# A change to a kernel

A Trainium2 kernel in raw Bass. Each change is traced through the code before it is run; then its result is given, and at the end why.

## The inputs

The reference program's inputs, by name, type and shape:

~~~text
x: float32 [64, 128, 256]
ctx_1024: float32 [64, 128, 256]
mask_Bx1x1xS2_if1: int32 [64, 1, 1, 128]
L0_xattn_W_Q: float32 [16, 256, 16]
L0_xattn_W_K: float32 [16, 256, 16]
L0_xattn_W_V: float32 [16, 256, 16]
L0_xattn_g_w: float32 [256, 256]
L0_xattn_g_b: float32 [256]
L0_xattn_out_w: float32 [256, 256]
L0_xattn_out_b: float32 [256]
L0_ffn_W_r: float32 [256, 256]
L0_ffn_W_k: float32 [256, 256]
L0_ffn_W_v: float32 [256, 256]
L0_ffn_mu_r: float32 [256]
L0_ffn_mu_k: float32 [256]
L1_xattn_Wq: float32 [256, 256]
L1_xattn_bq: float32 [256]
L1_xattn_Wk: float32 [256, 256]
L1_xattn_bk: float32 [256]
L1_xattn_Wv: float32 [256, 256]
L1_xattn_bv: float32 [256]
L1_xattn_Wo: float32 [256, 256]
L1_xattn_bo: float32 [256]
L1_ffn_w_gate: int32 [768, 256]
L1_ffn_w_up: int32 [768, 256]
L1_ffn_w_down: int32 [256, 768]
~~~

## The kernel

This version passes the check below. Parts that the changes do not touch are left out, as marked.

~~~python
from contextlib import ExitStack
import concourse.bass as bass
from concourse import mybir
P = 128
SEQ = 64
GS = 2
NG = SEQ // GS
D = 256
NC = D // P
H = 16
HD = D // H
HP = 2 * HD
PAIRS = H // 2
QUADS = H // 4
HID = 768
NHC = HID // P
EPS = 1e-5
NEWTON = 3
NEG = -1e9
F32 = mybir.dt.float32
F32R = mybir.dt.float32r
BF16 = mybir.dt.bfloat16
I32 = mybir.dt.int32
ALU = mybir.AluOpType
# ... lines 25 to 31 stand in the diff
if len(AB_ITEMS) % 2 or len(CD_ITEMS) % 2:
    raise ValueError("each ring bank has the same number of items in every iteration")
class Signal:
    def __init__(self, sem, per):
        self.sem, self.per = sem, per
    def wait(self, eng, it, count=None):
        eng.wait_ge(self.sem, it * self.per + (self.per if count is None else count))
    def wait_prev(self, eng, it, count=None):
        if isinstance(it, int) and it == 0:
            return
        eng.wait_ge(self.sem, (it - 1) * self.per + (self.per if count is None else count))
class Ring:
# ... lines 44 to 49 left out
    def claim(self, pe, it, name):
        b, k = self.where[name]
        if isinstance(it, int) and it * self.per + k == 0:
            return self.banks[b]
        pe.wait_ge(self.drained[b], it * self.per + k)
        return self.banks[b]
    def wait(self, eng, it, name):
        b, k = self.where[name]
        eng.wait_ge(self.filled[b], it * self.per + k + 1)
        return self.banks[b]
    def done(self, eng, it, name):
        b, k = self.where[name]
        eng.wait_ge(self.drained[b], it * self.per + k + 1)
    def fill(self, ins, name):
        ins.then_inc(self.filled[self.where[name][0]], 1)
    def drain(self, ins, name):
        ins.then_inc(self.drained[self.where[name][0]], 1)
def build(nc, io):
    ctx = ExitStack()
    with ctx:
# ... lines 70 to 75 left out
        names = ["a_q", "a_q_rot", "a_k", "a_k_rot", "a_v", "a_gate", "a_out",
                 "b_r", "b_k", "b_v", "c_q", "c_k", "c_v", "c_out"]
# ... lines 78 to 80 left out
        W["d_down"] = (sb("d_down_hi", [P, NHC, D], F32R), sb("d_down_lo", [P, NHC, D], F32R))
        decay = sb("decay", [P, H, P])
        rope = sb("rope", [P, 4, P])
        ident = sb("ident", [P, P])
        ident_bf = sb("ident_bf", [P, P], BF16)
        sel = sb("sel", [P, PAIRS + 1, P], BF16)
        bias = sb("bias", [P, 4, D])
        cols = sb("cols", [P, 10])
# ... lines 89 to 96 left out
        COL = {"mu_r": 0, "mu_k": 2, "bq": 4, "bk": 6, "even": 8, "odd": 9}
# ... lines 98 to 107 left out
                self.rstd = sb(f"{n}_rstd", [P, GS])
        class Chain:
            def __init__(self, n):
                self.x_hi = sb(f"{n}_x_hi", [P, NC, GS * P], F32R)
                self.x_lo = sb(f"{n}_x_lo", [P, NC, GS * P], F32R)
                self.t1 = sb(f"{n}_t1", [P, 2 * D])
                self.t2 = sb(f"{n}_t2", [P, 2 * D])
                self.qk = sb(f"{n}_qk", [P, 2, 2 * D])
                self.qv_hi = sb(f"{n}_qv_hi", [P, NC, GS, 2, P], F32R)
# ... lines 117 to 122 stand in the diff
                self.xb = sb(f"{n}_xb", [P, GS, D])
                self.norm = Norm(n)
                self.ring = [psum(f"{n}_ring{i}", [P, 512]) for i in range(2)]
                self.o = psum(f"{n}_o", [P, QUADS, GS, P])
        AB, CD = Chain("ab"), Chain("cd")
        A0 = Norm("a0")
        sg = sb("sg", [P, GS, D])
        x2 = sb("x2", [P, GS, D])
        xs = sb("xs", [P, NC, GS, P + 1])
# ... lines 132 to 138 left out
        mx = sb("mx", [P, PAIRS, GS, 2])
# ... lines 140 to 143 left out
        r_ab = Ring(AB.ring, [sem("ab_filled0"), sem("ab_filled1")], [sem("ab_drained0"), sem("ab_drained1")], AB_ITEMS)
        r_cd = Ring(CD.ring, [sem("cd_filled0"), sem("cd_filled1")], [sem("cd_drained0"), sem("cd_drained1")], CD_ITEMS)
        def signals(**per):
            return {n: Signal(sem(n), k) for n, k in per.items()}
        S = signals(
            x_in=16, ctx_in=16, a_stats=2, a_aggr=2, a_small=2, a_rstd=1, a_xhat=2, a_x_hi=1, a_c_hi=1,
            a_th=1, a_sg=1, a_xb=1, a_qk=2, a_qv_hi=2, a_qv_lo=2, a_k_hi=1, a_k_lo=1,
            a_pv=PAIRS, a_osb=2, a_sq=2, a_ssq=2, a_gvar=1, a_ghalf=1,
# ... lines 152 to 156 left out
            c_part0=NC, c_part1=NC, c_pv=PAIRS, c_osb=2, c_rz=2, c_y_hi=1,
            d_stats=2, d_aggr=2, d_small=2, d_rstd=1, d_xhat=2, d_x_hi=1,
            d_th=NHC, d_a=NHC, d_h_hi=NHC, d_h_lo=NHC, d_down=NHC, d_x4=1, out_done=16,
# ... lines 160 to 175 left out
        stage = [AB.qk[:].rearrange("p a n -> p (a n)"), CD.qk[:].rearrange("p a n -> p (a n)")]
# ... lines 177 to 179 left out
        for n, (hi, lo) in W.items():
            src = io[n].rearrange("(c p) n -> p c n", p=P)
            if n in names:
                parts.append((n, flat(hi), flat(lo), src))
            else:
                for c in range(hi.shape[1]):
                    parts.append((n, hi[:, c, :], lo[:, c, :], src[:, c:c + 1, :]))
# ... lines 187 to 189 left out
        def seqs(u):
            return slice(GS * u, GS * u + GS) if isinstance(u, int) else bass.ds(GS * u, GS)
        @block.sync
        def _(sp):
            for dst, src in ((decay[:], io["decay"]), (rope[:], io["rope"]), (ident[:], io["ident"]),
                             (cols[:, COL["even"]:COL["odd"] + 1], io["parity"]),
                             (cols[:, 0:2], io["mu_r"].rearrange("(c p) -> p c", p=P)),
                             (cols[:, 2:4], io["mu_k"].rearrange("(c p) -> p c", p=P)),
                             (cols[:, 4:6], io["bq"].rearrange("(c p) -> p c", p=P)),
                             (cols[:, 6:8], io["bk"].rearrange("(c p) -> p c", p=P)),
# ... lines 200 to 203 left out
                             (CD.t1[0:SEQ, 0:P].bitcast(I32), io["mask"].rearrange("b i j k -> b (i j k)")),
                             (flat(AB.p)[:, 0:PAIRS * P], io["sel"][:, 0:PAIRS * P]),
                             (CD.t2[:, 0:P], io["sel"][:, PAIRS * P:(PAIRS + 1) * P])):
                sp.dma_start(dst, src, allow_slow_non_contiguous=True).then_inc(load, 16)
# ... lines 208 to 213 left out
            def loads(u):
# ... lines 215 to 217 left out
                if not (isinstance(u, int) and u == 0):
# ... lines 219 to 223 left out
            def store(j):
                S["d_x4"].wait(sp, j)
# ... lines 226 to 239 left out
        def _(pe):
# ... lines 241 to 243 left out
            def channel_major(ring, it, item, n, x_hi, x_lo, width=NC, base=0, out=None):
                bank = ring.claim(pe, it, item) if out is None else out
                ins = None
                for m in range(width):
                    dst = bank[:, m * 256:(m + 1) * 256]
                    k = 0
                    for c in range(NC):
                        w_hi, w_lo = wterms(n, c, slice(base + m * P, base + (m + 1) * P))
                        for w, x in ((w_hi, x_hi), (w_lo, x_hi), (w_hi, x_lo)):
                            ins = pe.matmul(dst, w, x[:, c, :], start=(k == 0), stop=(k == 3 * NC - 1))
                            k += 1
                return ins
            def token_major(bank, n, x_hi, x_lo, chunks=NC):
                ins = None
                for s in range(GS):
                    dst = bank[:, s * D:(s + 1) * D]
                    k = 0
                    for c in range(chunks):
                        w_hi, w_lo = wterms(n, c, slice(0, D))
                        xh, xl = x_hi[:, c, s * P:(s + 1) * P], x_lo[:, c, s * P:(s + 1) * P]
                        for x, w in ((xh, w_hi), (xl, w_hi), (xh, w_lo)):
                            ins = pe.matmul(dst, x, w, start=(k == 0), stop=(k == 3 * chunks - 1))
                            k += 1
                return ins
            def transposes(bank, src):
                ins = None
                for c in range(NC):
                    for s in range(GS):
                        o = (c * GS + s) * P
                        ins = pe.transpose(bank[:, o:o + P], src[:, s * D + c * P:s * D + (c + 1) * P], ident[:])
                return ins
            def scores(ch, bank, p, add_max):
                c, g = p // 4, p % 4
                r = slice(32 * g, 32 * g + 32)
                ins = None
                for s in range(GS):
                    dst = bank[:, s * 256:(s + 1) * 256]
                    t = slice(s * P, (s + 1) * P)
                    q_h = ch.qv_hi[r, c, s, :, :].rearrange("p a q -> p (a q)")
                    q_l = ch.qv_lo[r, c, s, :, :].rearrange("p a q -> p (a q)")
                    terms = ((ch.k_hi[r, c, t], q_h), (ch.k_lo[r, c, t], q_h), (ch.k_hi[r, c, t], q_l))
                    for i, (k, q) in enumerate(terms):
                        ins = pe.matmul(dst, k, q, start=(i == 0), stop=(i == 2 and not add_max))
                    if add_max:
                        ins = pe.matmul(dst, sel[:, p, :], m_T[:, s, :, :].rearrange("r a q -> r (a q)"),
                                        start=False, stop=True)
                return ins
            def attend(ch, p):
                ins = None
                for s in range(GS):
                    for par in range(2):
                        h = 2 * p + par
                        j, quad = h % 4, h // 4
                        ins = pe.matmul(ch.o[32 * j:32 * j + 32, quad, s, :], ch.v[:, s, h, :],
                                        ch.p[:, p % 2, s, par, :], start=True, stop=True, skip_group_check=True,
                                        tile_position=(0, 32 * j))
                return ins
# ... lines 301 to 309 stand in the diff
                S["ctx_in"].wait(pe, u)
                r_ab.fill(transposes(bank, cin[:].rearrange("p s c -> p (s c)")), "ctx_T")
            def x_T(u):
                bank = r_ab.claim(pe, u, "x_T")
                S["a_xhat"].wait(pe, u)
                r_ab.fill(transposes(bank, sg[:].rearrange("p s c -> p (s c)")), "x_T")
            def a_v(u):
                bank = r_ab.claim(pe, u, "v")
                r_ab.done(pe, u, "ctx_T")
                r_ab.fill(token_major(bank, "a_v", c_hi, c_lo), "v")
            def a_gate(u):
                bank = r_ab.claim(pe, u, "gate")
                r_ab.fill(token_major(bank, "a_gate", AB.x_hi, AB.x_lo), "gate")
# ... lines 323 to 326 left out
            def a_score(u, p):
                bank = r_ab.claim(pe, u, f"score{p}")
# ... lines 329 to 333 left out
                r_ab.fill(scores(AB, bank, p, False), f"score{p}")
            def a_attend(u, p):
                r_ab.done(pe, u, f"score{p}")
# ... lines 337 to 339 left out
                if p == PAIRS // 2:
                    S["a_osb"].wait_prev(pe, u, 2)
                attend(AB, p).then_inc(S["a_pv"].sem, 1)
# ... lines 343 to 346 left out
            def a_y_T(u):
                bank = r_ab.claim(pe, u, "y_T")
                S["a_yg"].wait(pe, u)
                r_ab.fill(transposes(bank, AB.t2[:]), "y_T")
            def a_out(u):
                bank = r_ab.claim(pe, u, "out")
                r_ab.done(pe, u, "y_T")
                r_ab.fill(token_major(bank, "a_out", AB.y[:, 0], AB.y[:, 1]), "out")
            def x1_T(u):
                bank = r_ab.claim(pe, u, "x1_T")
                S["b_xhat"].wait(pe, u)
                r_ab.fill(transposes(bank, AB.t1[:]), "x1_T")
            def b_recept(u):
                bank = r_ab.claim(pe, u, "recept")
                S["b_xr_hi"].wait(pe, u)
                S["b_xr_lo"].wait(pe, u)
                r_ab.fill(token_major(bank, "b_r", AB.x_hi, AB.x_lo), "recept")
            def b_key(u):
                S["b_xk_hi"].wait(pe, u)
                S["b_xk_lo"].wait(pe, u)
                r_ab.fill(channel_major(r_ab, u, "key", "b_k", AB.k_hi, AB.k_lo), "key")
            def b_mix(u):
                bank = r_ab.claim(pe, u, "mix")
                S["b_k2_hi"].wait(pe, u)
                S["b_k2_lo"].wait(pe, u)
                r_ab.fill(token_major(bank, "b_v", AB.y[:, 0], AB.y[:, 1]), "mix")
            def c_k(u):
                r_ab.fill(channel_major(r_ab, u, "c_k", "c_k", c_hi, c_lo), "c_k")
            def c_v(u):
                bank = r_ab.claim(pe, u, "c_v")
                r_ab.fill(token_major(bank, "c_v", c_hi, c_lo), "c_v")
            def c_x_T(j):
                bank = r_cd.claim(pe, j, "x_T")
                S["c_xhat"].wait(pe, j)
                r_cd.fill(transposes(bank, CD.qk[:, 0, :]), "x_T")
# ... lines 382 to 384 left out
            def c_rough(j, p):
                bank = r_cd.claim(pe, j, f"rough{p}")
                if p == 0:
                    S["c_q_hi"].wait(pe, j)
                    S["c_kv"].wait(pe, j)
                    S["c_mask"].wait(pe, j)
                c, g = p // 4, p % 4
                r = slice(32 * g, 32 * g + 32)
                ins = None
                for s in range(GS):
                    dst = bank[:, s * 256:(s + 1) * 256]
                    kv = CD.y[r, :, :, :].rearrange("p v c (s k) -> p v c s k", s=GS)[:, :, c, s, :]
                    pe.matmul(dst, q_hi[r, c, s * P:(s + 1) * P], kv, start=True, stop=False)
                    ins = pe.matmul(dst, sel[:, PAIRS, :], mask_add[:, s * P:(s + 1) * P].rearrange("r (o k) -> r o k", o=1)
                                    .broadcast_to([P, 2, P]), start=False, stop=True)
                r_cd.fill(ins, f"rough{p}")
            def c_max_T(j):
                bank = r_cd.claim(pe, j, "max_T")
                S["c_part1"].wait(pe, j)
                bf = bank[:].bitcast(BF16)
                for s in range(GS):
                    for par in range(2):
                        o = (s * 2 + par) * P
                        ins = pe.transpose(bf[:, o:o + P],
                                           mx_parts[:, s, par, :, :].rearrange("q a b -> q (a b)"), ident_bf[:])
                r_cd.fill(ins, "max_T")
            def c_score(j, p):
                bank = r_cd.claim(pe, j, f"score{p}")
# ... lines 413 to 418 left out
                r_cd.fill(scores(CD, bank, p, True), f"score{p}")
            def c_attend(j, p):
                r_cd.done(pe, j, f"score{p}")
                if p == 0:
                    r_ab.done(pe, j, "c_v")
                    S["d_x4"].wait_prev(pe, j)
                if p == PAIRS // 2:
# ... lines 426 to 431 left out
            def c_y_T(j):
                bank = r_cd.claim(pe, j, "y_T")
                r_cd.done(pe, j, "o_T0")
                r_cd.done(pe, j, "o_T1")
                r_cd.fill(transposes(bank, CD.t1[:]), "y_T")
            def c_out(j):
                bank = r_cd.claim(pe, j, "out")
                r_cd.done(pe, j, "y_T")
                r_cd.fill(token_major(bank, "c_out", CD.y[:, 0], CD.y[:, 1]), "out")
            def x3_T(j):
                bank = r_cd.claim(pe, j, "x3_T")
                S["d_xhat"].wait(pe, j)
                r_cd.fill(transposes(bank, CD.t1[:]), "x3_T")
# ... lines 445 to 451 left out
            def d_down(j, i):
                S["d_h_hi"].wait(pe, j, i + 1)
                S["d_h_lo"].wait(pe, j, i + 1)
                acc = CD.o[:, 0:2, :, :].rearrange("p a b c -> p (a b c)")
                w_hi, w_lo = W["d_down"][0][:, i, :], W["d_down"][1][:, i, :]
                for s in range(GS):
                    h_hi = CD.qv_hi[:, i % 2, 0, :, :].rearrange("p a b -> p (a b)")[:, s * P:(s + 1) * P]
                    h_lo = CD.qv_lo[:, i % 2, 0, :, :].rearrange("p a b -> p (a b)")[:, s * P:(s + 1) * P]
                    for k, (h, w) in enumerate(((h_hi, w_hi), (h_lo, w_hi), (h_hi, w_lo))):
                        ins = pe.matmul(acc[:, s * D:(s + 1) * D], h, w,
                                        start=(i == 0 and s == 0 and k == 0), stop=(i == NHC - 1 and k == 2),
                                        skip_group_check=True)
                ins.then_inc(S["d_down"].sem, 1)
            def body(u, j, i):
                ab, c, d = u is not None, j is not None, i is not None
                if ab:
                    x_T(u)
                    ctx_T(u)
                    a_proj(u, "q", "a_q", AB.x_hi, AB.x_lo)
# ... lines 471 to 482 stand in the diff
                    d_down(i, 1)
                for p in range(PAIRS + 1):
                    if ab and p < PAIRS:
                        a_score(u, p)
                    if d and p in (0, 2, 4):
                        d_hidden(i, p // 2 + 3)
# ... lines 489 to 515 stand in the diff
                    if ab and p == 1:
                        a_out(u)
                    if c and p > 0:
                        c_attend(j, p - 1)
                    if ab and p == 4:
                        x1_T(u)
                    if ab and p == PAIRS - 1:
                        b_recept(u)
                if ab:
                    b_key(u)
                if c:
# ... lines 527 to 533 stand in the diff
                if ab:
                    b_mix(u)
                if c:
                    c_out(j)
            pe.wait_ge(load, 16 * NLOAD)
            pe.wait_ge(mask_prep, 4)
            pe.transpose(AB.ring[0][:, 0:SEQ], CD.t2[0:SEQ, 0:P], ident[0:SEQ, 0:SEQ])
            pe.transpose(AB.ring[0][:, SEQ:2 * SEQ], CD.t2[0:SEQ, P:2 * P], ident[0:SEQ, 0:SEQ]).then_inc(mask_T, 1)
            pe.wait_ge(w_lo_done, len(parts))
# ... lines 543 to 552 left out
        def _(act):
# ... lines 554 to 556 left out
            def x_hi(ring, it, item, ch, sig):
                bank = ring.wait(act, it, item)
                act.activation(flat(ch.x_hi), bank[:], ACT.Copy).then_inc(S[sig].sem, 1)
            def values(u):
                bank = r_ab.wait(act, u, "v")
                r_ab.drain(act.activation(AB.v[:, :, :, 0:HD].rearrange("p s h e -> p (s h) e"),
                                          bank[:].rearrange("p (a e) -> p a e", e=HD), ACT.Copy), "v")
            def by_parity(dst, src, par):
                return act.activation(dst[:].rearrange("p c s a t -> p (c s) a t")[:, :, par, :],
                                      src.rearrange("p (a t) -> p a t", t=P), ACT.Copy,
                                      scale=cols[:, COL["even"] + par:COL["even"] + par + 1])
            def qv_high(ch, it, n):
                if n == "a":
# ... lines 570 to 575 stand in the diff
                S["c_q_lo"].wait(act, j)
                for par in range(2):
                    by_parity(CD.qv_lo, CD.t2[:], par).then_inc(S["c_qv_lo"].sem, 1)
            def a_th(u):
                r_ab.done(act, u, "gate")
                act.activation(AB.t2[:], AB.t1[:], ACT.Tanh, scale=0.5).then_inc(S["a_th"].sem, 1)
            def a_k_hi(u):
                S["a_qk"].wait(act, u, 2)
# ... lines 584 to 590 stand in the diff
                S["a_sg"].wait(act, u)
                act.activation(AB.t1[:, s * D:(s + 1) * D].rearrange("p (h e) -> p h e", e=HD),
                               bank[:].rearrange("p (h e) -> p h e", e=HP)[:, :, 0:HD],
                               ACT.Square).then_inc(S["a_sq"].sem, 1)
            def y_hi(ring, it, ch, n):
                bank = ring.wait(act, it, "y_T")
                act.activation(flat(ch.y[:, 0]), bank[:], ACT.Copy).then_inc(S[n + "_y_hi"].sem, 1)
            def b_xs(u):
                bank = r_ab.wait(act, u, "x1_T")
                r_ab.drain(act.activation(xs[:, :, :, 1:P + 1].rearrange("p c s t -> p (c s) t"),
                                          bank[:].rearrange("p (a t) -> p a t", t=P), ACT.Copy), "x1_T")
            def b_xr_hi(u):
                S["b_xr"].wait(act, u)
                act.activation(flat(AB.x_hi), AB.t2[:], ACT.Copy).then_inc(S["b_xr_hi"].sem, 1)
            def b_xk_hi(u):
                S["b_xk"].wait(act, u)
                act.activation(flat(AB.k_hi), AB.qk[:, 0, :], ACT.Copy).then_inc(S["b_xk_hi"].sem, 1)
            def b_th(u):
                bank = r_ab.wait(act, u, "recept")
                S["b_xr_lo"].wait(act, u)
                r_ab.drain(act.activation(AB.t2[:], bank[:], ACT.Tanh, scale=0.5), "recept")
            def b_relu(u):
                bank = r_ab.wait(act, u, "key")
                act.activation(AB.qk[:, 1, :], bank[:], ACT.Relu).then_inc(S["b_relu"].sem, 1)
            def b_k2_hi(u):
                r_ab.done(act, u, "key")
                act.activation(flat(AB.y[:, 0]), AB.t1[:], ACT.Copy).then_inc(S["b_k2_hi"].sem, 1)
            def plus_bias(ring, j, item, slot, col):
                bank = ring.wait(act, j, item)
                for m in range(NC):
                    ins = act.activation(CD.qk[:, slot, m * 256:(m + 1) * 256], bank[:, m * 256:(m + 1) * 256],
                                         ACT.Identity, bias=col[:, m:m + 1])
                ring.drain(ins, item)
            def c_k_hi(j):
                r_ab.done(act, j, "c_k")
                act.activation(flat(CD.k_hi), CD.qk[:, 1, :], ACT.Copy).then_inc(S["c_k_hi"].sem, 1)
# ... lines 627 to 634 left out
            def c_exp(j, p):
                bank = r_cd.wait(act, j, f"score{p}")
# ... lines 637 to 641 left out
                for s in range(GS):
                    ins = act.activation(flat(CD.p[:, p % 2, s]), bank[:, s * 256:(s + 1) * 256],
                                         ACT.Exp, bias=kcols[:, s, 1:2], scale=kcols[:, s, 0:1])
                r_cd.drain(ins, f"score{p}")
            def d_th(j, i):
                bank = r_cd.wait(act, j, f"hidden{i}")
                act.activation(CD.t1[:, (i % 2) * 256:(i % 2) * 256 + 256], bank[:, 0:256], ACT.Tanh,
                               scale=0.5 / 127.0).then_inc(S["d_th"].sem, 1)
            def d_h_hi(j, i):
                r_cd.done(act, j, f"hidden{i}")
                if i >= 2:
                    S["d_down"].wait(act, j, i - 1)
                act.activation(flat(CD.qv_hi[:, i % 2, 0]), CD.t2[:, (i % 2) * 256:(i % 2) * 256 + 256],
                               ACT.Copy).then_inc(S["d_h_hi"].sem, 1)
            def body(u, j, i):
                ab, c, d = u is not None, j is not None, i is not None
                if ab:
                    x_hi(r_ab, u, "x_T", AB, "a_x_hi")
                    ctx_hi(u)
                    qv_high(AB, u, "a")
# ... lines 662 to 676 left out
                for p in range(PAIRS):
                    if d and p in (0, 2, 4):
                        d_th(i, p // 2 + 3)
                        d_h_hi(i, p // 2 + 3)
                    if ab and p == 5:
                        osb(AB, "a", u, 0)
                if c:
                    x_hi(r_cd, j, "x_T", CD, "c_x_hi")
                if ab:
# ... lines 686 to 699 stand in the diff
                    y_hi(r_ab, u, AB, "a")
                if c:
                    c_mT(j)
                for p in range(PAIRS):
                    if c:
                        c_exp(j, p)
                    if ab and p == 4:
                        b_xs(u)
                    if c and p == 5:
                        osb(CD, "c", j, 0)
                    if ab and p == 6:
                        b_xr_hi(u)
                        b_xk_hi(u)
                if ab:
                    b_th(u)
                if c:
                    osb(CD, "c", j, 1)
# ... lines 717 to 725 stand in the diff
            for i, part in enumerate(parts):
                act.wait_ge(w_ready, i + 1)
                act.activation(part[1], wf[i % 2][:, 0:width(part)], ACT.Copy).then_inc(w_hi_done, 1)
            act.wait_ge(mask_T, 1)
            for i in range(2):
                act.activation(key_tab[:, :, i], AB.ring[0][:, i * SEQ:(i + 1) * SEQ], ACT.Copy).then_inc(act_const, 1)
            act.activation(bq4[:], cols[:, COL["bq"]:COL["bq"] + 2], ACT.Copy, scale=0.25).then_inc(act_const, 1)
            act.wait_ge(act_const, NACT_CONST)
            act.wait_ge(v_zero, 1)
# ... lines 735 to 742 left out
        def _(dve):
            def stats(nm, it, n, x):
                for s in range(GS):
                    dve.bn_stats(nm.stats[:, s, :], x[:, s, :]).then_inc(S[n + "_stats"].sem, 1)
                for s in range(GS):
                    S[n + "_stats"].wait(dve, it, s + 1)
                    apart(dve)
                    dve.bn_aggr(nm.mv[:, s, :], nm.stats[:, s, :]).then_inc(S[n + "_aggr"].sem, 1)
            def low(ring, it, item, sig, lo, hi):
                bank = ring.wait(dve, it, item)
                S[sig].wait(dve, it)
# ... lines 754 to 758 left out
            def a_gate(u):
                bank = r_ab.wait(dve, u, "gate")
                r_ab.drain(dve.tensor_tensor(AB.t1[:].rearrange("p (s n) -> p s n", s=GS), bank[:].rearrange("p (s n) -> p s n", s=GS),
                                             bias[:, 0:1, :].broadcast_to([P, GS, D]), ALU.add), "gate")
            def a_sg(u):
                S["a_th"].wait(dve, u)
                dve.scalar_tensor_tensor(flat(sg), AB.t2[:], 1.0, AB.t1[:], ALU.add, ALU.mult).then_inc(S["a_sg"].sem, 1)
            def a_rotate(u, i):
# ... lines 767 to 770 left out
                dst = AB.t2 if i % 2 else AB.t1
                r_ab.drain(dve.tensor_tensor(rows(dst[:]), rows(bank[:]), table(i), ALU.mult), item)
            def a_qv_low(u):
                for par in range(2):
                    S["a_qv_hi"].wait(dve, u, par + 1)
                    dve.scalar_tensor_tensor(AB.qv_lo[:].rearrange("p c s a t -> p (c s) a t")[:, :, par, :],
                                             rows(AB.qk[:, 0, :]), cols[:, COL["even"] + par:COL["even"] + par + 1],
                                             raw(AB.qv_hi[:]).rearrange("p c s a t -> p (c s) a t")[:, :, par, :],
                                             ALU.mult, ALU.subtract).then_inc(S["a_qv_lo"].sem, 1)
            def c_values(u):
                bank = r_ab.wait(dve, u, "c_v")
                if not (isinstance(u, int) and u == 0):
                    r_cd.wait(dve, u - 1, "o_T1")
                r_ab.drain(dve.tensor_tensor(CD.v[:, :, :, 0:HD], bank[:].rearrange("p (s h e) -> p s h e", s=GS, e=HD),
                                             bias[:, 2:3, :].rearrange("p o (h e) -> p o h e", e=HD).broadcast_to([P, GS, H, HD]),
                                             ALU.add), "c_v")
            def k_low(ch, it, n):
                S[n + "_k_hi"].wait(dve, it)
                dve.tensor_tensor(flat(ch.k_lo), ch.qk[:, 1, :], raw(flat(ch.k_hi)), ALU.subtract).then_inc(S[n + "_k_lo"].sem, 1)
            def a_decay(u, p):
                bank = r_ab.wait(dve, u, f"score{p}")
                if p >= 2:
                    S["a_pv"].wait(dve, u, p - 1)
                r_ab.drain(dve.tensor_tensor(AB.p[:, p % 2].rearrange("k s a q -> k s (a q)"),
                                             bank[:].rearrange("k (s n) -> k s n", s=GS),
                                             decay[:, 2 * p:2 * p + 2, :].rearrange("k (o a) q -> k o (a q)", o=1).broadcast_to([P, GS, 2 * P]),
                                             ALU.mult), f"score{p}")
            def heads(bank):
                return bank[:].rearrange("p (h e) -> p h e", e=HP)[:, :, 0:HD]
            def a_ssq(u, s):
                S["a_sq"].wait(dve, u, s + 1)
                dve.tensor_reduce(ssq[:, s, :], AB.t1[:, s * D:(s + 1) * D].rearrange("p (h e) -> p h e", e=HD),
# ... lines 803 to 808 left out
            def residual(ring, it, ch, n):
                bank = ring.wait(dve, it, "out")
                S[n + "_xb"].wait(dve, it)
                ring.drain(dve.tensor_tensor(flat(ch.xb), bank[:], flat(ch.xb), ALU.add), "out")
            def b_shift(u):
                r_ab.done(dve, u, "x1_T")
                now = xs[:, :, :, 1:P + 1].rearrange("p c s t -> p (c s) t")
                before = xs[:, :, :, 0:P].rearrange("p c s t -> p (c s) t")
                dve.tensor_tensor(rows(AB.t1[:]), now, before, ALU.subtract).then_inc(S["b_d"].sem, 1)
                S["b_d"].wait(dve, u)
                for dst, mu, sig in ((AB.t2[:], "mu_r", "b_xr"), (AB.qk[:, 0, :], "mu_k", "b_xk")):
                    for c in range(NC):
                        dve.scalar_tensor_tensor(rows(dst)[:, GS * c:GS * c + GS, :], rows(AB.t1[:])[:, GS * c:GS * c + GS, :],
                                                 cols[:, COL[mu] + c:COL[mu] + c + 1], xs[:, c, :, 0:P],
                                                 ALU.mult, ALU.add).then_inc(S[sig].sem, 1)
            def b_lows(u):
                S["b_xr_hi"].wait(dve, u)
                dve.tensor_tensor(flat(AB.x_lo), AB.t2[:], raw(flat(AB.x_hi)), ALU.subtract).then_inc(S["b_xr_lo"].sem, 1)
                S["b_xk_hi"].wait(dve, u)
                dve.tensor_tensor(flat(AB.k_lo), AB.qk[:, 0, :], raw(flat(AB.k_hi)), ALU.subtract).then_inc(S["b_xk_lo"].sem, 1)
            def b_k2(u):
                bank = r_ab.wait(dve, u, "key")
                S["b_relu"].wait(dve, u)
                r_ab.drain(dve.tensor_tensor(AB.t1[:], bank[:], AB.qk[:, 1, :], ALU.mult), "key")
            def b_k2_lo(u):
                S["b_k2_hi"].wait(dve, u)
                dve.tensor_tensor(flat(AB.y[:, 1]), AB.t1[:], raw(flat(AB.y[:, 0])), ALU.subtract).then_inc(S["b_k2_lo"].sem, 1)
            def b_x2(u):
                bank = r_ab.wait(dve, u, "mix")
                r_ab.done(dve, u, "recept")
                r_ab.drain(dve.scalar_tensor_tensor(flat(AB.p[:, 0]), AB.t2[:], 1.0, bank[:], ALU.add, ALU.mult), "mix")
                r_ab.done(dve, u, "mix")
                if not (isinstance(u, int) and u == 0):
                    S["c_xb"].wait(dve, u - 1)
                    S["c_xhat"].wait(dve, u - 1)
                dve.tensor_tensor(flat(x2), flat(AB.xb), flat(AB.p[:, 0]), ALU.add).then_inc(S["b_x2"].sem, 1)
# ... lines 845 to 848 left out
            def c_kv(j):
                r_ab.done(dve, j, "c_k")
                for par in range(2):
                    dve.tensor_scalar(flat(CD.y[:, par]), CD.qk[:, 1, :], cols[:, COL["even"] + par:COL["even"] + par + 1],
                                      None, ALU.mult).then_inc(S["c_kv"].sem, 1)
            def c_max(j, p):
                bank = r_cd.wait(dve, j, f"rough{p}")
                r_cd.drain(dve.tensor_reduce(mx[:, p, :, :].rearrange("q s a -> q (s a)"),
                                             bank[:].rearrange("q (a k) -> q a k", k=P), AX_X, ALU.max), f"rough{p}")
            def c_parts(j):
                r_cd.done(dve, j, f"rough{PAIRS - 2}")
                r_cd.done(dve, j, f"rough{PAIRS - 1}")
                parts_ = mx_parts[:].rearrange("q s a g r -> q (s a) g r")
                for c in range(NC):
                    m = mx[:, 4 * c:4 * c + 4, :, :].rearrange("q g s a -> q (s a) g")
                    dve.tensor_copy(parts_[:, :, :, c], m).then_inc(S["c_part0"].sem, 1)
                for c in range(NC):
                    m = mx[:, 4 * c:4 * c + 4, :, :].rearrange("q g s a -> q (s a) g")
                    S["c_part0"].wait(dve, j, c + 1)
                    dve.tensor_tensor(parts_[:, :, :, NC + c], m, parts_[:, :, :, c], ALU.subtract).then_inc(S["c_part1"].sem, 1)
            def c_y(j, s):
# ... lines 870 to 873 left out
                r_cd.drain(dve.tensor_tensor(CD.t1[:, s * D:(s + 1) * D].rearrange("p (h e) -> p h e", e=HD), heads(bank),
                                             rz[:, s, :].rearrange("p (h o) -> p h o", o=1).broadcast_to([P, H, HD]), ALU.mult), f"o_T{s}")
            def d_h(j, i):
                bank = r_cd.wait(dve, j, f"hidden{i}")
                half_ = slice((i % 2) * 256, (i % 2) * 256 + 256)
                S["d_th"].wait(dve, j, i + 1)
                dve.scalar_tensor_tensor(CD.t1[:, half_], CD.t1[:, half_], 1.0, bank[:, 0:256], ALU.add, ALU.mult).then_inc(S["d_a"].sem, 1)
                S["d_a"].wait(dve, j, i + 1)
                if i >= 2:
                    S["d_h_lo"].wait(dve, j, i - 1)
                r_cd.drain(dve.tensor_tensor(CD.t2[:, half_], bank[:, 256:512], CD.t1[:, half_], ALU.mult), f"hidden{i}")
            def d_x4(j):
                S["d_down"].wait(dve, j)
                S["out_done"].wait_prev(dve, j)
                dve.scalar_tensor_tensor(xo.rearrange("p s n -> p (s n)"), CD.o[:, 0:2, :, :].rearrange("p a b c -> p (a b c)"), 0.5 / 127.0 ** 3,
                                         flat(CD.xb), ALU.mult, ALU.add).then_inc(S["d_x4"].sem, 1)
# ... lines 890 to 892 left out
            def body(u, j, i, n=None):
# ... lines 894 to 898 left out
                if d:
                    r_cd.done(dve, i, "out")
                    stats(CD.norm, i, "d", CD.xb)
# ... lines 902 to 912 left out
                if c:
                    S["b_x2"].wait(dve, j)
                    stats(CD.norm, j, "c", x2)
# ... lines 916 to 919 left out
                for p in range(PAIRS):
                    if ab:
                        a_decay(u, p)
                    if c and p == 1:
                        k_low(CD, j, "c")
                    if d and p in (0, 2, 4):
                        d_h(i, p // 2 + 3)
                    if c and p == 3:
                        c_kv(j)
                    if c and p == 5:
                        low(r_cd, j, "x_T", "c_x_hi", flat(CD.x_lo), flat(CD.x_hi))
                    if ab and p == PAIRS - 2:
# ... lines 932 to 957 stand in the diff
                    r_ab.done(dve, u, "out")
                    stats(AB.norm, u, "b", AB.xb)
                if n is not None:
                    first_stats(n)
                if ab:
                    b_shift(u)
                    b_lows(u)
                    b_k2(u)
                    b_k2_lo(u)
# ... lines 967 to 971 left out
                if c:
                    low(r_cd, j, "y_T", "c_y_hi", flat(CD.y[:, 1]), flat(CD.y[:, 0]))
# ... lines 974 to 984 left out
            dve.tensor_copy(ident_bf[:], ident[:]).then_inc(dve_const, 1)
            dve.tensor_copy(flat(sel)[:, 0:PAIRS * P], flat(AB.p)[:, 0:PAIRS * P]).then_inc(dve_const, 1)
            dve.tensor_copy(sel[:, PAIRS, :], CD.t2[:, 0:P]).then_inc(dve_const, 1)
            dve.wait_ge(dve_const, NDVE_CONST)
            m01, add = CD.t2[0:SEQ, 0:P], CD.t2[0:SEQ, P:2 * P]
            dve.tensor_scalar(m01, CD.t1[0:SEQ, 0:P].bitcast(I32), 0.0, None, ALU.not_equal).then_inc(mask_prep, 1)
# ... lines 991 to 996 left out
            for i, part in enumerate(parts):
# ... lines 998 to 1001 left out
                src, dst = stage[i % 2][:, 0:w], wf[i % 2][:, 0:w]
                if n == "a_v":
                    per_head = src.rearrange("p (h e) -> p h e", e=HD)
# ... lines 1005 to 1011 left out
                elif n.startswith("d_"):
                    dve.tensor_copy(dst, src.bitcast(I32)).then_inc(w_ready, 1)
                else:
                    dve.tensor_scalar(dst, src, SCALES.get(n, 1.0), None, ALU.mult).then_inc(w_ready, 1)
# ... lines 1016 to 1027 left out
        def _(pool):
            def norm(nm, it, n, x, dst):
                S[n + "_aggr"].wait(pool, it)
                apart(pool)
                pool.tensor_scalar(nm.negmean[:], nm.mv[:, :, 0], -1.0, 1.0, ALU.mult, ALU.mult).then_inc(S[n + "_small"].sem, 1)
                pool.tensor_scalar(nm.vareps[:], nm.mv[:, :, 1], EPS, 1.0, ALU.add, ALU.mult).then_inc(S[n + "_small"].sem, 1)
                S[n + "_small"].wait(pool, it)
                pool.tensor_tensor(nm.rstd[:], nm.vareps[:], half[:, 0:GS], ALU.pow).then_inc(S[n + "_rstd"].sem, 1)
                S[n + "_rstd"].wait(pool, it)
                apart(pool)
                for s in range(GS):
                    pool.tensor_scalar(dst[:, s * D:(s + 1) * D], x[:, s, :], nm.negmean[:, s:s + 1], nm.rstd[:, s:s + 1],
                                       ALU.add, ALU.mult).then_inc(S[n + "_xhat"].sem, 1)
            def bias_rows(i):
                return bias[:, i:i + 1, :].broadcast_to([P, GS, D])
            def a_xb(u):
                pool.tensor_tensor(AB.xb[:], xin[:], bias_rows(1), ALU.add).then_inc(S["a_xb"].sem, 1)
            def c_xb(j):
                S["d_x4"].wait_prev(pool, j)
                pool.tensor_tensor(CD.xb[:], x2[:], bias_rows(3), ALU.add).then_inc(S["c_xb"].sem, 1)
            def a_rotated(u, i):
                r_ab.done(pool, u, ("q_rot", "k_rot")[i])
                r_ab.done(pool, u, ("q", "k")[i])
                pool.tensor_tensor(AB.qk[:, i, :], AB.t1[:], AB.t2[:], ALU.add).then_inc(S["a_qk"].sem, 1)
            def c_q_lo(j):
                S["c_q_hi"].wait(pool, j)
                r_cd.done(pool, j, "q")
                pool.tensor_tensor(CD.t2[:], CD.qk[:, 0, :], raw(flat(q_hi)), ALU.subtract).then_inc(S["c_q_lo"].sem, 1)
            def a_gn(u):
                S["a_ssq"].wait(pool, u)
                apart(pool)
                pool.tensor_scalar(gn_var[:], ssq[:], 1.0 / HD, EPS, ALU.mult, ALU.add).then_inc(S["a_gvar"].sem, 1)
                pool.tensor_scalar(gn_neg_half[:], ssq[:], -0.5 / HD, -0.5 * EPS, ALU.mult, ALU.add).then_inc(S["a_ghalf"].sem, 1)
                S["a_gvar"].wait(pool, u)
                apart(pool)
                pool.tensor_scalar(gn_rstd[:].bitcast(I32), gn_var[:].bitcast(I32), -0.5, float(0x5F3759DF), ALU.mult, ALU.add).then_inc(S["a_grstd"].sem, 1)
                S["a_ghalf"].wait(pool, u)
                for k in range(NEWTON):
                    S["a_grstd"].wait(pool, u, k + 1)
# ... lines 1067 to 1072 left out
                    pool.tensor_tensor(gn_rstd[:], gn_sq[:], gn_rstd[:], ALU.mult).then_inc(S["a_grstd"].sem, 1)
            def a_yg(u, s):
                r_ab.done(pool, u, f"o_T{s}")
                pool.tensor_tensor(AB.t2[:, s * D:(s + 1) * D], flat(AB.p[:, 0])[:, s * D:(s + 1) * D], sg[:, s, :],
                                   ALU.mult).then_inc(S["a_yg"].sem, 1)
            def d_h_lo(j, i):
                S["d_h_hi"].wait(pool, j, i + 1)
                half_ = slice((i % 2) * 256, (i % 2) * 256 + 256)
                pool.tensor_tensor(flat(CD.qv_lo[:, i % 2, 0]), CD.t2[:, half_], raw(flat(CD.qv_hi[:, i % 2, 0])),
# ... lines 1082 to 1092 stand in the diff
                if c:
                    norm(CD.norm, j, "c", x2, CD.qk[:, 0, :])
                if d:
                    d_h_lo(i, 1)
                    d_h_lo(i, 2)
                if ab:
                    a_xb(u)
                if d:
                    d_h_lo(i, 3)
                    d_h_lo(i, 4)
                    d_h_lo(i, 5)
# ... lines 1104 to 1111 left out
                if ab:
                    norm(AB.norm, u, "b", AB.xb, AB.t1[:])
                if n is not None:
                    norm(A0, n, "a", xin, flat(sg))
# ... lines 1116 to 1120 left out
            norm(A0, 0, "a", xin, flat(sg))
# ... lines 1122 to 1128 left out
def constants():
    import numpy as np
    f = np.float32
    half_ = HD // 2
# ... lines 1133 to 1135 left out
    inv_freq = (f(1.0) / f(10000.0) ** (np.arange(half_, dtype=f) / f(half_))).astype(f)
# ... lines 1137 to 1151 left out
    sel = np.zeros((P, PAIRS + 1, P), f)
    for p in range(PAIRS):
        row = 32 * (p % 4) + p // 4
        sel[row, p] = sel[row + NC, p] = -1
    sel[0, PAIRS] = 1
    return {"rope": rope, "decay": decay, "ident": np.eye(P, dtype=f), "parity": parity, "sel": sel.reshape(P, -1)}
def kernel(**inputs):
# ... lines 1159 to 1168 left out
    arrays = {
# ... lines 1170 to 1172 left out
        "a_v": heads_out(i["L0_xattn_W_V"]), "a_gate": turned(i["L0_xattn_g_w"]), "a_out": turned(i["L0_xattn_out_w"]),
# ... lines 1174 to 1176 left out
        "c_q": turned(i["L1_xattn_Wq"]), "c_k": turned(i["L1_xattn_Wk"]), "c_v": turned(i["L1_xattn_Wv"]),
        "c_out": turned(i["L1_xattn_Wo"]), "bq": i["L1_xattn_bq"], "bk": i["L1_xattn_bk"],
        "bv": i["L1_xattn_bv"], "bo": i["L1_xattn_bo"],
        "d_gate": turned(i["L1_ffn_w_gate"]), "d_up": turned(i["L1_ffn_w_up"]), "d_down": turned(i["L1_ffn_w_down"]),
# ... lines 1181 to 1183 left out
    io = {n: nc.dram_tensor(f"in_{n}", a.shape, mybir.dt.from_np(a.dtype), kind="ExternalInput").ap() for n, a in arrays.items()}
    io["out"] = nc.dram_tensor("out_x", (SEQ, P, D), F32, kind="ExternalOutput").ap()
# ... lines 1186 to 1188 left out
~~~

## The check

Each version is built for the chip and then run in the instruction-level simulator with its race detector on. The run must end, and the outputs must be finite and agree with the reference within bounds. A version can fail by a data race, a semaphore race, a deadlock, NaN or inf, wrong values, a read of memory that it has not written, or a refusal by the build. The simulator fills memory that was never written with NaN and refuses most reads of bytes that still belong to an earlier tile. The race detector takes semaphore waits and drains, with what follows from them, as order. Queue order serves between TensorE's matmuls and transposes, except in the row-tile case below; on another engine it does not order a compute instruction's write after an earlier compute instruction's read, whatever the distance. It also counts as data races, when nothing orders them, two engines on one PSUM bank and 32-partition quadrant, reads included; two matmuls from different row tiles of one tiling mode into one bank and quadrant; and two Pool instructions in which different Q7 cores both read or both write the same 16 partitions, the cores being counted from each operand's start partition. A wait on an engine's compute instruction covers its earlier compute instructions. Most reads of SBUF or PSUM bytes last written under another tensor's name are refused, padding included.

## Change 1, to the kernel above

~~~diff
--- before.py
+++ after.py
@@ -25,7 +25,7 @@
 ACT = mybir.ActivationFunctionType
 AX_X = mybir.AxisListType.X
 AB_ITEMS = (["x_T", "ctx_T", "q", "q_rot", "k", "k_rot", "v"] + [f"score{p}" for p in range(PAIRS - 1)]
-            + ["gate", f"score{PAIRS - 1}", "o_T0", "o_T1", "y_T", "out", "x1_T", "recept", "key", "c_k", "c_v", "mix"])
+            + ["gate", f"score{PAIRS - 1}", "o_T0", "o_T1", "c_k", "y_T", "out", "x1_T", "recept", "key", "c_v", "mix"])
 CD_ITEMS = (["x_T", "q"] + [f"rough{p}" for p in range(PAIRS)] + ["max_T"]
             + [f"score{p}" for p in range(PAIRS)] + ["o_T0", "o_T1", "y_T", "out", "x3_T"]
             + [f"hidden{i}" for i in range(NHC)])
@@ -117,6 +117,7 @@
                 self.qv_lo = sb(f"{n}_qv_lo", [P, NC, GS, 2, P], F32R)
                 self.k_hi = sb(f"{n}_k_hi", [P, NC, GS * P], F32R)
                 self.k_lo = sb(f"{n}_k_lo", [P, NC, GS * P], F32R)
+                self.o_sb = [self.qk[:, 0, :], self.t2[:]]
                 self.v = sb(f"{n}_v", [P, GS, H, HP])
                 self.p = sb(f"{n}_p", [P, 2, GS, 2, P])
                 self.y = sb(f"{n}_y", [P, 2, NC, GS * P], F32R)
@@ -301,9 +302,8 @@
             def heads_to_tokens(ch, bank, s):
                 ins = None
                 for quad in range(QUADS):
-                    ins = pe.transpose(bank[:, quad * P:(quad + 1) * P],
-                                       ch.qk[:].rearrange("p a b -> p (a b)")[:, (quad * GS + s) * P:(quad * GS + s + 1) * P],
-                                       ident[:])
+                    src = ch.o_sb[quad // 2][:, (quad % 2 * GS + s) * P:(quad % 2 * GS + s + 1) * P]
+                    ins = pe.transpose(bank[:, quad * P:(quad + 1) * P], src, ident[:])
                 return ins
             def ctx_T(u):
                 bank = r_ab.claim(pe, u, "ctx_T")
@@ -471,12 +471,10 @@
                     a_proj(u, "q_rot", "a_q_rot", AB.x_hi, AB.x_lo)
                     a_proj(u, "k", "a_k", c_hi, c_lo)
                     a_proj(u, "k_rot", "a_k_rot", c_hi, c_lo)
+                    a_v(u)
                 if d:
                     x3_T(i)
                     d_hidden(i, 0)
-                if ab:
-                    a_v(u)
-                if d:
                     d_hidden(i, 1)
                     d_down(i, 0)
                     d_hidden(i, 2)
@@ -489,27 +487,26 @@
                         d_down(i, p // 2 + 2)
                     if ab and p == PAIRS - 2:
                         a_gate(u)
-                    if d and p == 6:
-                        d_down(i, NHC - 1)
                     if c and p == PAIRS - 1:
                         c_q(j)
                     if ab and p > 0:
                         a_attend(u, p - 1)
                     if c and p == 5:
                         c_x_T(j)
-                if c:
-                    c_rough(j, 0)
-                    c_rough(j, 1)
+                if d:
+                    d_down(i, NHC - 1)
                 if ab:
                     a_o_T(u, 0)
                     a_o_T(u, 1)
-                if c:
-                    for p in range(2, PAIRS):
+                for p in range(PAIRS):
+                    if c:
                         c_rough(j, p)
+                    if ab and p == 3:
+                        c_k(u)
+                if c:
+                    c_max_T(j)
                 if ab:
                     a_y_T(u)
-                if c:
-                    c_max_T(j)
                 for p in range(PAIRS + 1):
                     if c and p < PAIRS:
                         c_score(j, p)
@@ -527,7 +524,6 @@
                     c_o_T(j, 0)
                     c_o_T(j, 1)
                 if ab:
-                    c_k(u)
                     c_v(u)
                 if c:
                     c_y_T(j)
@@ -570,6 +566,7 @@
                     S["a_qk"].wait(act, it, 1)
                 else:
                     r_cd.done(act, it, "q")
+                    S["d_down"].wait_prev(act, it)
                 for par in range(2):
                     by_parity(ch.qv_hi, ch.qk[:, 0, :], par).then_inc(S[n + "_qv_hi"].sem, 1)
             def c_qv_lo(j):
@@ -584,7 +581,7 @@
                 act.activation(flat(AB.k_hi), AB.qk[:, 1, :], ACT.Copy).then_inc(S["a_k_hi"].sem, 1)
             def osb(ch, n, it, half_):
                 S[n + "_pv"].wait(act, it, 4 * half_ + 4)
-                act.activation(ch.qk[:, half_, :], ch.o[:, 2 * half_:2 * half_ + 2, :, :].rearrange("p a b c -> p (a b c)"),
+                act.activation(ch.o_sb[half_], ch.o[:, 2 * half_:2 * half_ + 2, :, :].rearrange("p a b c -> p (a b c)"),
                                ACT.Copy).then_inc(S[n + "_osb"].sem, 1)
             def a_sq(u, s):
                 bank = r_ab.wait(act, u, f"o_T{s}")
@@ -686,14 +683,17 @@
                     a_th(u)
                 if c:
                     c_q_hi(j)
+                if ab:
+                    osb(AB, "a", u, 1)
+                if c:
                     plus_bias(r_cd, j, "q", 0, bq4)
-                if ab:
-                    osb(AB, "a", u, 1)
-                if c:
-                    qv_high(CD, j, "c")
                 if ab:
                     a_sq(u, 0)
                     a_sq(u, 1)
+                if c:
+                    qv_high(CD, j, "c")
+                if ab:
+                    plus_bias(r_ab, u, "c_k", 1, cols[:, COL["bk"]:COL["bk"] + 2])
                 if c:
                     c_qv_lo(j)
                 if ab:
@@ -717,9 +717,6 @@
                 if ab:
                     b_relu(u)
                     b_k2_hi(u)
-                    if not (isinstance(u, int) and u == 0):
-                        r_cd.wait(act, u - 1, "o_T1")
-                    plus_bias(r_ab, u, "c_k", 1, cols[:, COL["bk"]:COL["bk"] + 2])
                 if c:
                     y_hi(r_cd, j, CD, "c")
             act.wait_ge(load, 16 * NLOAD)
@@ -932,26 +929,20 @@
                         a_gate(u)
                 if ab:
                     a_sg(u)
-                if d:
-                    d_x4(i)
                 if c:
                     c_max(j, 0)
-                    c_max(j, 1)
                 if ab:
                     a_ssq(u, 0)
                     a_ssq(u, 1)
                 if c:
-                    c_max(j, 2)
-                    c_max(j, 3)
-                    c_max(j, 4)
-                    c_max(j, 5)
+                    for p in range(1, PAIRS):
+                        c_max(j, p)
+                    c_parts(j)
                 if ab:
                     a_y(u, 0)
                     a_y(u, 1)
-                if c:
-                    c_max(j, 6)
-                    c_max(j, 7)
-                    c_parts(j)
+                if d:
+                    d_x4(i)
                 if ab:
                     low(r_ab, u, "y_T", "a_y_hi", flat(AB.y[:, 1]), flat(AB.y[:, 0]))
                     residual(r_ab, u, AB, "a")
@@ -1082,11 +1073,10 @@
                                    ALU.subtract).then_inc(S["d_h_lo"].sem, 1)
             def body(u, j, i, n=None):
                 ab, c, d = u is not None, j is not None, i is not None
+                if d:
+                    norm(CD.norm, i, "d", CD.xb, CD.t1[:])
                 if ab:
                     a_rotated(u, 0)
-                if d:
-                    norm(CD.norm, i, "d", CD.xb, CD.t1[:])
-                if ab:
                     a_rotated(u, 1)
                 if d:
                     d_h_lo(i, 0)
~~~

### Trace

1. Hunks in order.
 - AB_ITEMS: "c_k" moves from after "key" to after "o_T1".
 - Chain gains `o_sb = [qk[:, 0, :], t2]`, and `heads_to_tokens` reads its source there.
 - PE body: `a_v` now precedes the d work. `d_down(NHC-1)` follows the pair loop. Both `a_o_T` precede all roughs. `c_k(u)` sits after rough3, and `c_max_T` precedes `a_y_T`. The old `c_k` call goes.
 - ACT: `qv_high` for c gains a `d_down` wait_prev. `osb` writes `o_sb[half_]`. `osb(AB,"a",u,1)` now precedes `plus_bias` q, and `plus_bias` c_k moves up without its o_T1 wait.
 - DVE: c_max 1..7 and `c_parts` go before `a_y`, and `d_x4` goes after `a_y`.
 - Pool: the d norm goes ahead of both `a_rotated` calls.

2. Ring numbering. AB_ITEMS is now x_T 0, ctx_T 1, q 2, q_rot 3, k 4, k_rot 5, v 6, score0..6 at 7..13, gate 14, score7 15, o_T0 16, o_T1 17, c_k 18, y_T 19, out 20, x1_T 21, recept 22, key 23, c_v 24, mix 25. That makes 26 items, 13 per bank. The lines building `where` are left out; the even-count check points to alternate banks. On that reading c_k is bank 0, k=9, following o_T0 with k=8. PE call order x1_T, recept, key, c_v, mix matches the list, and gate before score7 matches p == 6.

3. Shapes of `o_sb`. `qk[:, 0, :]` and `t2` are both [P, 512]. For quads 0..3 the indices are half 0,0,1,1 and offsets (quad%2*2+s)*128, at most 384..512. The old flat offset (quad*GS+s)*P reached 512 and up for quad 2, which is now `t2` offset 0. The reads agree with what `osb` writes. ACT reading PSUM and writing SBUF in F32 is legal.

4. AB.t2 has a new writer. Who else uses it before o_T? `a_th` has `act.activation(AB.t2[:], AB.t1[:], ACT.Tanh, scale=0.5)`, and DVE `a_sg` has `S["a_th"].wait(dve, u)` followed by `scalar_tensor_tensor(flat(sg), AB.t2[:], 1.0, AB.t1[:], ...)`. So tanh stays live in `t2` until `a_sg` has read it. Does anything hold `osb(AB,"a",u,1)` back until then?

5. Body with u=0, no c and no d. ACT runs `a_th`, then `osb(AB, "a", 0, 1)`, whose only wait is `S["a_pv"].wait(act, 0, 8)`. The eighth `a_pv` comes from `attend(AB, 7)`, behind `r_ab.done(pe, 0, "score7")`, which is DVE's drain in `a_decay(0, 7)`. In DVE order `a_gate` is at p = 6, `a_decay(7)` at p = 7, and `a_sg` only after the loop. The a_pv chain thus covers DVE through `a_decay(7)`, one instruction short of `a_sg`.

6. Could another path carry `a_sg` into ACT? Its semaphore is awaited in `a_sq` by `S["a_sg"].wait(act, u)`, which comes after `osb` half 1 in ACT order. The hidden lines of `a_attend` are unchanged, and no printed line makes PE wait for `a_sg`. The ACT write of `AB.t2` is unordered with the DVE read of `AB.t2`. If the write comes early, the gate is computed from attention output. The old destination `qk[:, 1, :]` had no such reader. This is a write-after-read race in the very first iteration.

7. Other accesses to `AB.t2`: Pool `a_yg` writes it after `r_ab.done(pool, u, "o_T{s}")`. That drain follows the fill of the transposes on PE. Half s=0 of `t2` may be written when o_T0 is drained, while the o_T1 transposes still read `t2[:, 128:256]` as quad 2, s=1. Is that ordered? DVE `a_y(0)` comes after `a_ssq(u, 1)`, which waits for the second `a_sq`, which waited for o_T1 to be filled. That closes it.

8. `plus_bias` c_k writes `CD.qk[:, 1, :]` while `k_low(CD, j)` and `c_kv(j)` read it on DVE for the preceding iteration. ACT waits for c_k filled, and PE's claim waits for the o_T0 drain. The body of `a_y` is left out, but `a_sq` only increments `a_sq`, `a_ssq` reads `AB.t1`, and `a_yg` relies on `done(o_T)`, so the drain is DVE's `a_y`, after `c_kv`. The write is ordered. CD `osb` half 1 no longer uses slot 1, so the removed o_T1 wait is not needed for that.

9. That claim raises a cycle. Take u=1, j=0: PE order is o_T0, o_T1, rough0..3, `c_k(1)`, rough4. `c_k` claims bank 0 with drained >= 13+9 = 22, so it needs `a_y(1, 0)`. DVE order is c_max 0, `a_ssq`, c_max 1..7, `c_parts`, `a_y`. `c_max(0, 4)` waits for rough4 to be filled, which PE issues after `c_k`. PE therefore waits for DVE and DVE for PE: a deadlock in the first body with both ab and c. In body 0 there are no c_max calls, so that body completes.

10. Remaining moves. `qv_high` c now waits for the previous `d_down` before writing CD.qv_hi, and PE issues the last `d_down` before the roughs, which adds no cycle. `d_x4` after `a_y` waits for `d_down`, already issued. The d norm on Pool needs stats issued at the start of the DVE body; part of that is left out.

11. Weighing. There are two faults. The `AB.t2` write by `osb` against the `a_sg` read is unordered on every schedule and is met in body 0. The cycle among c_k, rough4 and `a_y` stops the run one body later. The race detector should speak first, naming ACT's write and DVE's read of `AB.t2`; the deadlock is the second choice.

Verdict before the run: it fails with a data race (chance of passing: 2 in 100).

### Result

The version failed with a data race.

~~~text
RaceCondition: Single-core race (core 0)
WRITE(ab_t2) without proper synchronization with prior op READ(ab_t2) which is DVE instruction #64, but this WRITE is only synchronized with DVE instructions through #63.
Prior Instruction I-3743 : DVE TensorScalarPtr wait:S[a_th]>=1 out=[dt.float32@sg_set:[[512, 128], [1, 512]]] in=[dt.float32@ab_t2_set:[[512, 128], [1, 512]], 1, dt.float32@ab_t1_set:[[512, 128], [1, 512]]] op0=AluOpType.add reverse0=False op1=AluOpType.mult reverse1=False apply_transpose=False is_tensor_scalar_addr=False is_scalar_tensor_tensor=True is_tensor_tensor_scan=False negate_second_output=False  update:S[a_sg]++1
Current Instruction I-2992 : ACT Activation wait:S[a_pv]>=8 out=[dt.float32@ab_t2_set:[[512, 128], [1, 512]]] in=[dt.float32@ab_o_set+512:[[1024, 128], [1, 512]], 0, 1, 0] func=ActivationFunctionType.Copy  update:S[a_osb]++1
~~~

## Trying a fix

Steps 4 to 6 found this race: DVE #64 is `a_sg` reading `ab_t2`, while ACT's `osb` write, behind `a_pv` >= 8, is synchronized only through DVE #63. Step 9's `c_k` cycle also needs repair, as does Pool's `CD.t2` reuse once `d_down(NHC-1)` follows `c_q`.

~~~diff
--- before.py
+++ after.py
@@ -502,5 +502,5 @@
                     if c:
                         c_rough(j, p)
-                    if ab and p == 3:
+                    if ab and p == PAIRS - 1:
                         c_k(u)
                 if c:
@@ -685,4 +685,5 @@
                     c_q_hi(j)
                 if ab:
+                    S["a_sg"].wait(act, u)
                     osb(AB, "a", u, 1)
                 if c:
@@ -1042,4 +1043,5 @@
                 pool.tensor_tensor(AB.qk[:, i, :], AB.t1[:], AB.t2[:], ALU.add).then_inc(S["a_qk"].sem, 1)
             def c_q_lo(j):
+                S["d_h_lo"].wait_prev(pool, j)
                 S["c_q_hi"].wait(pool, j)
                 r_cd.done(pool, j, "q")
~~~

The `a_sg` wait orders the gate's read before `osb`, and DVE reaches `a_sg` without needing that `osb`. With `c_k` after rough7, every `c_max` can finish before `a_y` frees its bank. The `d_h_lo` wait orders Pool's last `CD.t2` read before its next write. The main risk is the left-out Pool order: `c_xb` ahead of `a_gn` would form a cycle with the later `d_x4`. Aliases in left-out lines are a smaller risk. Chance of passing: 70 in 100.

The patched version passed the check.

The patched version passed, so the reported race is gone, and the forecast's feared cycle through `c_xb` did not arise. It was not run on a chip. The patch cures: the `a_sg` wait supplies the missing order. It gives up issuing `c_k` between rough3 and rough4 and an early `osb` half 1. The `c_k` and `d_h_lo` hunks were not tested alone; the first rests partly on the left-out `a_y` and bank mapping, the second on the left-out `c_q`, `c_q_hi` and the place where Pool calls `c_q_lo`.

## Why change 1 failed

The deciding rule is that a write must be ordered, by semaphore waits or drains and what follows from them, after another engine's earlier read of the same bytes. It comes from the check's text and the Trainium skill's architecture page. Before the change `osb` wrote `ch.qk[:, half_, :]`, which `a_sg` does not touch, so its missing wait did no harm.

A chip is exposed too. That page says engines run in parallel, ordered only by semaphores, and calls unsynchronised access to the same memory a real hazard. If ACT's write overtakes the read, the gate is built from attention output; how often it would was not run.

The trace in hindsight. The trace's verdict was right for the reported fault, and step 5 decided it: the `a_pv` chain ends one DVE instruction short of `a_sg`.

Steps 7 to 9 rest on the unprinted drain in `a_y`, and steps 2 and 9 on the unprinted bank mapping. Recounted, `c_k` has index 18, so bank 0, k = 9, and its claim in body 1 needs 13 + 9 = 22. The cycle of step 9 is likely, but no run showed it. The patched version lacks it, because `c_k` follows rough7 and no `c_max` then waits for work that PE issues after `c_k`.

Step 10 passed over one effect: `c_q` is now issued before the last `d_down`, so its fill no longer implies the last `d_h_lo`. Pool's write of `CD.t2` in `c_q_lo` then lacks an order after Pool's own last read there, as far as the printed lines show. Step 11's count of two faults therefore likely misses a third, which no run showed. The patched version adds that wait in `c_q_lo`.

To carry over. When a result is redirected into an existing scratch buffer, list that buffer's last readers. In this check they include readers on the writer's own engine, unless it is TensorE, as with Pool's `CD.t2`. Then follow the writer's waits to see whether they reach those reads, or stop one instruction before them.
